# A change to a kernel

A Trainium2 kernel in raw Bass. Each change is traced through the code before it is run; then its result is given, and at the end why.

## The inputs

The reference program's inputs, by name, type and shape:

~~~text
x: float32 [16, 64, 256]
ctx_1024: float32 [16, 1601, 256]
L0_xattn_Wq: float32 [256, 256]
L0_xattn_bq: float32 [256]
L0_xattn_Wk: float32 [256, 256]
L0_xattn_bk: float32 [256]
L0_xattn_Wv: float32 [256, 256]
L0_xattn_bv: float32 [256]
L0_xattn_Wo: float32 [256, 256]
L0_xattn_bo: float32 [256]
L0_xattn_w1: float32 [64, 3]
L0_xattn_b1: float32 [64]
L0_xattn_w2: float32 [64, 64]
L0_xattn_b2: float32 [64]
L0_xattn_w3: float32 [1, 64]
L0_xattn_b3: float32 [1]
L0_attn_ln_g: float32 [256]
L0_attn_ln_b: float32 [256]
L0_attn_mix_w: float32 [256, 1, 3]
L0_attn_mix_b: float32 [256]
L0_attn_Wi: float32 [256, 256]
L0_attn_bi: float32 [256]
L0_attn_Wsin: float32 [256, 64]
L0_attn_bsin: float32 [64]
L0_attn_Wd: float32 [256, 64]
L0_attn_bd: float32 [64]
L0_attn_Wsel: float32 [256, 64]
L0_attn_bsel: float32 [64]
L0_attn_Wso: float32 [64, 256]
L0_attn_bso: float32 [256]
L0_attn_Wg: float32 [256, 256]
L0_attn_bg: float32 [256]
L0_attn_Wout: float32 [256, 256]
L0_attn_bout: float32 [256]
L0_ffn_w_gate: float32 [704, 256]
L0_ffn_w_up: float32 [704, 256]
L0_ffn_w_down: float32 [256, 704]
~~~

## The kernel

This version passes the check below. Parts that the changes do not touch are left out, as marked.

~~~python
from contextlib import ExitStack
import concourse.bass as bass
from concourse import mybir
ALU = mybir.AluOpType
ACT = mybir.ActivationFunctionType
AX = mybir.AxisListType
F32 = mybir.dt.float32
F32R = mybir.dt.float32r
I32 = mybir.dt.int32
P = 128
B = 16
SQ = 64
D = 256
DB = D // P
NTOK = B * SQ
TILES = NTOK // P
H = 16
HD = D // H
SK = 1601
NPAIR = H // 2
PPB = NPAIR // DB
QT4 = H // 4
TW = 4 * SQ
CH = [(0, 400), (400, 400), (800, 400), (1200, 401)]
NCH = len(CH)
CW = max(w for _, w in CH)
KTILES = (SK + P - 1) // P
KLAST = SK - (KTILES - 1) * P
GW = H // DB * SQ
S1U = NCH * NPAIR
S2U = KTILES * DB
VU = (KTILES + 1) // 2
DH = 64
SD = 64
FF = 704
FT = (FF + P - 1) // P
FLAST = FF - (FT - 1) * P
FC = FF // 2
QB = 16
EPS = 1e-5
NPR = 3
NKF = 2
LOG_T_MAX = 2.302585092994046
LOG_T_MIN = -LOG_T_MAX
STEPS = S1U
SQ_ACT = [u for u in range(S1U) if u % 4 == 3 or 1 <= u < 12]
SQ_DVE = [u for u in range(S1U) if u not in SQ_ACT]
HALF = P // 2
def before(u):
    return (u - 3, 0) if u >= 3 else ((S1U - 3, S1U - 2, S1U - 1)[(u + 1) % 3], 1)
PJ_PLAN = [(0, ("k", 4, 0)), (2, ("v", 4, 0)), (4, ("m", 0)), (6, ("m", 1)), (7, ("m", 2)), (8, ("k", 5, 0)),
           (10, ("v", 5, 0)), (12, ("k", 6, 0)), (14, ("v", 6, 0)), (16, ("k", 0, 1)), (18, ("v", 0, 1)),
           (20, ("k", 1, 1)), (22, ("v", 1, 1)), (24, ("k", 2, 1)), (26, ("v", 2, 1)), (28, ("k", 3, 1)),
           (30, ("v", 3, 1))]
N_M = sum(w[0] == "m" for _, w in PJ_PLAN)
N_OLD = sum(w[0] != "m" and w[-1] == 0 for _, w in PJ_PLAN)
N_NEW = len(PJ_PLAN) - N_M - N_OLD
CTX_AT = {3: (5, 0), 9: (6, 0), 13: (0, 1), 17: (1, 1), 21: (2, 1), 25: (3, 1), 29: (4, 1)}
UNTIL = [(lo + w - 1) // (2 * P) for lo, w in CH]
Q_AT = 12
MASK_AT = [13, 15]
Q_AT0, MASK_AT0 = 23, [25, 26]
S2_AT = [13 + v * 25 // (S2U - 1) for v in range(S2U)]
STATS_AT = [1, 3, 8, 9, 10]
W_AT, C_AT, GELU_AT = 2, 9, 5
DEN_AT = 9
FIN_AT = [10, 11]
Q2_AT = [10, 11]
COL = {}
for _n, _w in [("bq", 2), ("bk", 2), ("bv", 2), ("b1", 1), ("b2", 1), ("b3", 1), ("ln_g", 2), ("ln_b", 2),
               ("mix_w", 6), ("mix_b", 2), ("bi", 2), ("bsin", 1), ("bd", 1), ("bsel", 1), ("bso", 2), ("bg", 2)]:
    COL[_n] = sum(w for _, w in COL.values()), _w
NCOL = sum(w for _, w in COL.values())
CST = {"half": (0, 2), "par": (2, 2), "head": (4, QT4 * H)}
NCST = 4 + QT4 * H
QN = 10
WQ_CALLS = 6
WT_USES = 9
TL_USES = 15
NCONST, NLATE = 12, 8
SC_DIFF, SC_VAR, SC_CLIP, SC_Q2S, SC_N = 2, 11, 12, 17, 20
KS_N = 5
FIN_PV, FIN_N = 4, 7
SETUP_HALVES = 5
SETUP_MV = SETUP_LN = SETUP_HALVES + 2 * TILES
WQ_SLOT = {0: {2: 0, 8: 1, 14: 2, 20: 3}, 1: {10: 4, 16: 5}}
W_SLOT = {1: {8: 0, 11: 1, 14: 2, 17: 3, 20: 4, 23: 5}, 2: {8: 6, 11: 7, 14: 8}}
T_AT = {"wo": 12, "h_t": 18, "state": 21, "u": 23, "g": 25, "y": 27, "out": 29, "x_t": 36, "gate0": 38, "up0": 41,
        "gate1": 43, "up1": 46, "h_t0": 54, "h_t1": 56, "down": 58}
LN_AT = [14, 16, 31]
QUANT_AT = {LN_AT[2] + 1: (0, range(0, 5)), LN_AT[2] + 2: (0, range(5, 10)),
            **{T_AT["up1"] + 2 + i: (1, range(2 * i, 2 * i + 2)) for i in range(5)}}
TD_STEPS = ["x1a", "x1", "bn2", "ag2", "xin", "bn3", "base", "ag3", "h0", "c1g0", "c1g1", "c2g0", "c2g1", "c3g0",
            "c3g1", "dec", "dec2", "drive", "selh", "zero", "scan", "ss", "gg", "y0", "y1", "zm", "zt", "x2a", "x2",
            "bn4", "ag4", "xn4", "gate0", "up0", "gate1", "up1", "outs"]
TD = {n: i for i, n in enumerate(TD_STEPS)}
TD_N = len(TD_STEPS)
TA_STEPS = ["ht0", "ht1", "xst", "dec", "sel", "u0", "u1", "g0", "g1", "xq", "th0", "th1", "hq0", "hq1"]
TA = {n: i for i, n in enumerate(TA_STEPS)}
TA_N = len(TA_STEPS)
class Slot:
    def __init__(self, it, r, b=None):
        self.it, self.r, self.b = it, r, b
        self.first = 1 if b is None else 0
        self.par = r % 2
        self.tail = b is None or b >= 3
    def lin(self, k, c=0):
        return self.it * (2 * k) + (2 * k * self.first + k * self.r + c)
    def tile(self, k, c=0):
        return self.it * k + (c - k + k * self.first)
    def prev(self):
        if self.b is None:
            return Slot(self.it, self.r - 1)
        return Slot((self.b - 2) // 2, 1 + (self.b - 2) % 2, self.b - 1)
    def unit(self, step, lag):
        return (self, step - lag) if step >= lag else (self.prev(), STEPS + step - lag)
    def second(self, step, lag):
        at, s = (step - lag, self)
        if at < S2_AT[0]:
            at, s = STEPS + at, self.prev()
        return s, (S2_AT.index(at) if at in S2_AT else S2U)
    def td(self, name):
        return self.tile(TD_N, 1 if name is None else TD[name] + 2)
    def ta(self, name):
        return self.tile(TA_N, TA[name] + 1)
    def tl(self, use):
        return self.tile(TL_USES, use + 1)
    def qc(self, call):
        return self.tile(2 * QN, QN * (WQ_CALLS + call + 1))
    def q32(self, off):
        return self.it * 32 + 32 * ((self.r + off) // 2 + 1 + self.first)
    def loads(self, w, off):
        return self.it * (16 * VU) + 16 * (VU * self.first + (VU * (self.r + off) + w) // 2 + 1)
    def place(self, w, off):
        return (self.par + off + w) % NKF
    def q_at(self):
        return Q_AT0 if self.b == -1 else Q_AT
    def mask_at(self):
        return MASK_AT0 if self.b == -1 else MASK_AT
    def has(self, lo, hi):
        return self.b is None or lo <= self.b <= hi
    def pj(self, n):
        if self.b is None:
            return self.lin(N_M + N_OLD + N_NEW, N_NEW + N_OLD + N_NEW - (N_M + N_OLD + N_NEW) + n)
        full = N_M + N_OLD + N_NEW
        if self.b == -1:
            return n
        if self.b == 0:
            return N_NEW + n
        if self.b <= B - 1:
            return N_NEW + N_OLD + N_NEW + full * (self.b - 1) + n
        return N_NEW + N_OLD + N_NEW + full * (B - 2) + N_M + N_OLD + n
    def after(self, what):
        return next(use + 1 for _, use, w in self.plan() if w == what)
    def plan(self):
        got = []
        for step, what in PJ_PLAN:
            if what[0] == "m":
                ok = self.has(1, B)
            elif what[-1] == 0:
                ok = self.has(0, B - 1)
            else:
                ok = self.has(-1, B - 2)
            if ok:
                got.append((step, self.pj(len(got)), what))
        return got
def need(eng, sem, value):
    if isinstance(value, int) and value <= 0:
        return
    eng.wait_ge(sem, value)
def run(eng, slot):
    for b in (-1, 0, 1, 2):
        slot(Slot((b - 1) // 2, 1 + (b - 1) % 2, b))
    with eng.Fori(0, B // 2 - 2) as it:
        slot(Slot(it, 1))
        slot(Slot(it, 2))
    for b in range(B - 1, B + 3):
        slot(Slot((b - 1) // 2, 1 + (b - 1) % 2, b))
def build(nc, t, q_dram, out):
    ctx = ExitStack()
    with ctx:
        def sb(name, shape, dt=F32):
            return ctx.enter_context(nc.sbuf_tensor(name, shape, dt))
        def ps(name):
            return ctx.enter_context(nc.psum_tensor(name, [P, 512], F32))
        def sem(name):
            return ctx.enter_context(nc.semaphore(name))
# ... lines 188 to 192 left out
        wo = sb("wo", [P, DB, D])
        wkv = sb("wkv", [P, 2, 2, DB, D], F32R)
# ... lines 195 to 209 left out
        stage = sb("stage", [P, NKF, DB, 2 * P])
        cr = sb("cr", [P, NKF, 2, DB, 2 * P], F32R)
# ... lines 212 to 248 left out
        def part(n):
            taken[0] += n
            return late[:, taken[0] - n:taken[0]]
# ... lines 252 to 272 left out
        ctx_hi, ctx_lo = sem("ctx_hi"), sem("ctx_lo")
# ... lines 274 to 279 left out
        setup = sem("setup")
# ... lines 281 to 298 left out
        def col(name, k=0, n=P):
            return cols[0:n, COL[name][0] + k:COL[name][0] + k + 1]
        def cs(name, k=0):
            return cst[:, CST[name][0] + k:CST[name][0] + k + 1]
        block = ctx.enter_context(nc.Block())
        def span(start, size):
            return slice(start, start + size) if isinstance(start, int) else bass.ds(start, size)
        @block.sync
        def _(sp):
            def rowblocks(name):
                return t[name].rearrange("(c p) n -> p c n", p=P)
            sp.dma_start(xs[:, :, :], rowblocks("x")).then_inc(consts_in, 16)
            for w, n in ((wq, "wq"), (wk, "wk"), (wv, "wv"), (wo, "wo")):
                sp.dma_start(w[:, :, :], rowblocks(n)).then_inc(consts_in, 16)
            for w, n in ((ident, "ident"), (blockmask, "blockmask"), (cst, "cst"), (cols, "cols"),
                         (w2s, "w2"), (w3b, "w3b")):
                sp.dma_start(w[:, :], t[n]).then_inc(consts_in, 16)
            sp.dma_start(w1b[:, :, :], t["w1b"]).then_inc(consts_in, 16)
            def load_context(w, place, batch):
                lo = 2 * P * w
                n = min(2 * P, SK - lo)
                sp.dma_start(stage[:, place, :, 0:n], t["ctx"][batch, :, lo:lo + n]
                             .rearrange("a (c p) k -> p (a c) k", p=P)).then_inc(ctx_in[place], 16)
            for w in range(NKF):
                load_context(w, w, slice(0, 1))
# ... lines 324 to 326 left out
            def load_queries(par, start):
                for i in range(2):
                    sp.dma_start(qst[par][HALF * i:HALF * i + HALF, :, :],
                                 q_dram[:, span(start, SQ)].rearrange("(t p) n -> p t n", p=HALF)
                                 ).then_inc(q_in[par], 16)
            load_queries(0, 0)
            for w, n in ((gate_raw, "gate"), (up_raw, "up"), (down_raw, "down"), (wi, "wi"), (wg2, "wg2"),
                         (wout, "wout")):
                sp.dma_start(w[:, :, :], rowblocks(n)).then_inc(late_in, 16)
            sp.dma_start(wso[:, :], t["wso"]).then_inc(late_in, 16)
            sp.dma_start(wst[:, :, :, :].rearrange("p a c n -> p (a c) n"), rowblocks("wst")).then_inc(late_in, 16)
            def slot(s):
                if s.tail and s.r == 1:
                    need(sp, wt_out, WT_USES)
                    need(sp, td, s.td(None))
                    sp.dma_start(xt[:, :], t["x"][span(s.tile(P), P), :]).then_inc(xt_in, 16)
                for w in range(VU):
                    if s.b is None or -1 <= s.b <= B - 2:
# ... lines 345 to 348 left out
                        if s.b != -1 or w >= NKF:
                            need(sp, ctx_lo, s.lin(VU, VU + w - 1))
                            load_context(w, s.place(w, 1), span(s.lin(1, 1), 1))
                    if w == VU - 2 and s.tail and s.r == 2:
                        need(sp, td, s.td("outs"))
                        sp.dma_start(out[span(s.tile(P), P), :], outs[:, :]).then_inc(out_done, 16)
                if s.b == 2:
                    sp.wait_ge(wt_out, WT_USES)
                    sp.dma_start(rows[:, :, :], t["rows"]).then_inc(out_done, 16)
            run(sp, slot)
            sp.wait_ge(out_done, 16 * TILES + 16)
        @block.tensor
        def _(pe):
            pe.wait_ge(consts_in, 16 * NCONST)
            banks = [s1p[0], s1p[1], s1p[2], s2p[0]]
            for k in range(4):
                g, half = k % 2, k // 2
                pe.wait_ge(setup, SETUP_LN + 4 * (half + 1))
                for j in range(4):
                    mm = nc.tensor.transpose(banks[k][:, P * j:P * j + P], xn[:, 4 * half + j, P * g:P * g + P],
                                             ident[:, :])
                mm.then_inc(setup_pe, 1)
            for k in range(4):
                g, half = k % 2, k // 2
                pe.wait_ge(setup_act, 4)
                for d in range(DB):
                    mm = nc.tensor.matmul(banks[k][:, :], wq[:, d, P * g:P * g + P],
                                          xnt[:, d, 512 * half:512 * half + 512], start=(d == 0), stop=(d == DB - 1))
                mm.then_inc(setup_pe, 1)
            pe.wait_ge(setup_act, 8)
            def project(s, use, what):
                need(pe, pj_free, use)
                if what[0] == "m":
                    n = what[1]
                    if n == 0:
                        need(pe, sc, s.lin(SC_N, SC_VAR - SC_N))
                        for i in range(2):
                            for f in range(3):
                                mm = nc.tensor.matmul(pjp[0:DH, NPAIR * i:NPAIR * i + NPAIR], w1m[:, f, i, :],
                                                      feat[1 - s.par][:, f, :], start=(f == 0), stop=(f == 2))
                    elif n == 1:
                        mm = nc.tensor.matmul(pjp[:, 0:H], w2s[:, :], hid[:, 0, :], start=True, stop=True)
                    else:
                        mm = nc.tensor.matmul(pjp[:, 0:H], w3b[:, :], hid[:, 1, :], start=True, stop=True)
                else:
                    _, w, off = what
                    need(pe, ctx_lo, s.lin(VU, VU * off + w + 1))
                    parts = [(0, 0, 0), (0, 0, 1), (0, 1, 0), (0, 1, 1), (1, 0, 0), (1, 0, 1)]
                    c = cr[:, s.place(w, off), :, :, :]
                    if what[0] == "k":
                        n = 2 * P if w < VU - 1 else KLAST + KLAST % 2
                        for g in range(DB):
                            for cp, wp, d in parts:
                                mm = nc.tensor.matmul(pjp[:, 2 * P * g:2 * P * g + n], wkv[:, 0, wp, d, P * g:P * g + P],
                                                      c[:, cp, d, 0:n], start=(cp + wp + d == 0),
                                                      stop=((cp, d) == (1, 1)))
                    else:
                        for j in range(min(2, KTILES - 2 * w)):
                            m = P if 2 * w + j < KTILES - 1 else KLAST
                            for cp, wp, d in parts:
                                mm = nc.tensor.matmul(pjp[0:m, D * j:D * j + D], c[:, cp, d, P * j:P * j + m],
                                                      wkv[:, 1, wp, d, :], start=(cp + wp + d == 0),
                                                      stop=((cp, d) == (1, 1)))
                mm.then_inc(pj_full, 1)
            def scores(s, u):
# ... lines 414 to 418 left out
                if p == 0:
                    for done in (k_hi, k_lo, k_lo2):
                        need(pe, done, s.lin(VU, UNTIL[c] + 1))
                if u == (NCH - 1) * NPAIR:
                    need(pe, ks_ready, s.lin(KS_N, KS_N))
# ... lines 424 to 447 left out
            def probs(g, k):
                return acc[:, g, :] if k == 0 else pring[:, (DB * k + g - DB) % NPR, :]
# ... lines 450 to 462 left out
            def denominators(s):
                need(pe, p_added, s.lin(S2U - DB, -(S2U - DB)))
                for j in range(PPB):
                    for g in range(DB):
                        mm = nc.tensor.matmul(pvp[32 * j:32 * j + 32, 2 * P + P * g:2 * P + P * g + P], ones[:, :],
                                              acc[:, g, P * j:P * j + P], start=False, stop=True,
                                              skip_group_check=True)
                mm.then_inc(den_done, 1)
            def weights(use):
                if use == 0:
                    pe.wait_ge(late_in, 16 * NLATE)
                if use < 6:
                    raw = (gate_raw, up_raw)[use // 3]
                    pe.wait_ge(qc, QN * (2 * (use // 3) + (1 if use % 3 == 0 else 2)))
                    need(pe, wt_out, use)
                    k = use % 3
                    for d in range(DB):
                        for j in range(2):
                            mm = nc.tensor.transpose(tlp[:, 2 * P * d + P * j:2 * P * d + P * j + P],
                                                     raw[:, 2 * k + j, P * d:P * d + P], ident[:, :])
                else:
                    pe.wait_ge(qc, QN * 6)
                    need(pe, wt_out, use)
                    k = use - 6
                    for j in range(2):
                        m = min(P, FF - P * (2 * k + j))
                        for d in range(DB):
                            mm = nc.tensor.transpose(tlp[0:m, D * j + P * d:D * j + P * d + P],
                                                     down_raw[:, d, P * (2 * k + j):P * (2 * k + j) + m], ident[:, :])
                mm.then_inc(wt_full, 1)
            def tail(s, pos):
                def blocks(w, rhs, bias_free):
                    for g in range(DB):
                        for d in range(DB):
                            last = nc.tensor.matmul(tlp[:, P * g:P * g + P], w[:, d, P * g:P * g + P], rhs[:, d, :],
                                                    start=(d == 0), stop=(d == DB - 1))
                    return last
# ... lines 500 to 595 left out
        def _(act):
            banks = [s1p[0], s1p[1], s1p[2], s2p[0]]
            for k in range(4):
                g, half = k % 2, k // 2
                act.wait_ge(setup_pe, k + 1)
                nc.scalar.activation(xnt[:, g, 512 * half:512 * half + 512], banks[k][:, :],
                                     ACT.Identity).then_inc(setup_act, 1)
            act.wait_ge(setup, SETUP_HALVES)
            for k in range(4):
                g, half = k % 2, k // 2
# ... lines 606 to 608 left out
            def project(s, use, what):
                if what[0] == "v" or what == ("m", 2):
                    return
                need(act, pj_full, use + 1)
                if what[0] == "m":
                    n = what[1]
                    nc.scalar.activation(hid[:, n, :], pjp[0:DH, 0:H], ACT.Gelu,
                                         bias=col("b1" if n == 0 else "b2", 0, DH)).then_inc(pj_free, 1)
                    return
                _, w, off = what
                m = 2 * P if w < VU - 1 else KLAST
                if w == 0:
                    need(act, ks_ready, s.lin(KS_N, KS_N))
                for done in (k_lo, k_lo2):
                    need(act, done, s.lin(VU, VU * off + w + 1 - NKF))
                for g in range(DB):
                    mm = nc.scalar.activation(kf[:, s.place(w, off), g, 0:m], pjp[:, 2 * P * g:2 * P * g + m],
                                              ACT.Identity, bias=col("bk", g), accum_out=ksum[:, g, w:w + 1])
                mm.then_inc(pj_free, 1)
            def split_context(s, w, off):
                need(act, ctx_in[s.place(w, off)], s.loads(w, off))
                if w < NKF:
                    need(act, pj_full, s.after(("v", VU + w - NKF, 0)) if s.has(0, B) else 0)
                elif ("v", w - NKF, off) in [what for _, _, what in s.plan()]:
                    need(act, pj_full, s.after(("v", w - NKF, off)))
                else:
                    need(act, pj_full, s.prev().after(("v", w - NKF, 1)))
                nc.scalar.activation(cr[:, s.place(w, off), 0, :, :], stage[:, s.place(w, off), :, :],
                                     ACT.Identity).then_inc(ctx_hi, 1)
            def exp1(s, u):
                c, p = u // NPAIR, u % NPAIR
                w = CH[c][1]
                need(act, s1_max, s.lin(S1U, u + 1))
                was, back = before(u)
                if was in SQ_DVE:
                    need(act, s1_sq, s.lin(len(SQ_DVE), SQ_DVE.index(was) + 1 - len(SQ_DVE) * back))
                else:
                    need(act, s1_sqa, s.lin(len(SQ_ACT), SQ_ACT.index(was) + 1 - len(SQ_ACT) * back))
                nc.scalar.activation(ering[:, u % 3, 0:w], s1p[u % 3][:, 0:w], ACT.Exp,
                                     bias=negm[s.par][:, p, c:c + 1],
                                     accum_out=s1c[s.par][:, p, c:c + 1]).then_inc(s1_exp, 1)
            def squares(s, u):
                c, p = u // NPAIR, u % NPAIR
                e = ering[:, u % 3, 0:CH[c][1]]
                need(act, s1_exp, s.lin(S1U, u + 1))
                nc.scalar.activation(e, e, ACT.Square, accum_out=s2c[s.par][:, p, c:c + 1]).then_inc(s1_sqa, 1)
            def exp2(s, v):
                k, g = v // DB, v % DB
                m = P if k < KTILES - 1 else KLAST
                need(act, s2_full, s.lin(S2U, v + 1 - S2U))
                if k == 0:
                    need(act, den_done, s.lin(1, -1))
                    dst = acc[:, g, :]
                else:
                    need(act, p_added, s.lin(S2U - DB, v - DB - NPR + 1 - (S2U - DB)))
                    need(act, pv_done, s.lin(S2U, (v - NPR if v - NPR >= DB else v - NPR - DB) + 1 - S2U))
                    dst = pring[0:m, (v - DB) % NPR, :]
                nc.scalar.activation(dst, s2p[v % 2][0:m, :], ACT.Exp).then_inc(s2_exp, 1)
            def weights(use):
                act.wait_ge(wt_full, use + 1)
                if use < 6:
                    dst = (gate_t, up_t)[use // 3]
                    lo = 2 * P * (use % 3)
                    w = min(2 * P, FF - lo)
                    nc.scalar.activation(dst[:, :, lo:lo + w],
                                         tlp[:, :].rearrange("p (d n) -> p d n", d=DB)[:, :, 0:w],
                                         ACT.Identity).then_inc(wt_out, 1)
                elif use < 8:
                    k = 2 * (use - 6)
                    nc.scalar.activation(down_t[:, k:k + 2, :].rearrange("p a b -> p (a b)"), tlp[:, :],
                                         ACT.Identity).then_inc(wt_out, 1)
                else:
                    nc.scalar.activation(down_t[:, 4, :], tlp[:, 0:D], ACT.Identity)
                    nc.scalar.activation(down_t[0:FLAST, 5, :], tlp[0:FLAST, D:2 * D],
                                         ACT.Identity).then_inc(wt_out, 1)
            def tail(s, pos):
# ... lines 685 to 714 left out
                elif pos == T_AT["h_t0"] + 1:
                    need(act, tl_full, s.tl(12))
                    nc.scalar.activation(hqt[:, 0:4, :].rearrange("p a b -> p (a b)"), tlp[:, :],
                                         ACT.Identity).then_inc(ta, 1)
                elif pos == T_AT["h_t1"] + 1:
                    need(act, tl_full, s.tl(13))
                    nc.scalar.activation(hqt[:, 4, :], tlp[:, 0:P], ACT.Identity)
                    nc.scalar.activation(hqt[0:FLAST, 5, :], tlp[0:FLAST, P:2 * P], ACT.Identity).then_inc(ta, 1)
            def slot(s):
                plan = {step: (use, what) for step, use, what in s.plan()}
                for step in range(STEPS):
# ... lines 726 to 740 left out
                    if s_.has(0, B - 1) and u in SQ_ACT:
                        squares(s_, u)
                    s_, at = s.unit(step, 1)
                    uses = {step_: (use, what) for step_, use, what in s_.plan() if what[0] == "k"}
                    if at in uses:
                        project(s_, *uses[at])
                    if step in CTX_AT and s.has(*((-1, B - 2) if CTX_AT[step][1] else (0, B - 1))):
                        split_context(s, *CTX_AT[step])
                    if s.b in W_SLOT and step - 1 in W_SLOT[s.b]:
                        weights(W_SLOT[s.b][step - 1])
# ... lines 751 to 754 left out
            run(act, slot)
        @block.gpsimd
        def _(pool):
            nc.gpsimd.memset(powh[:, :], -0.5)
            nc.gpsimd.memset(epst[:, :], EPS).then_inc(setup_pool, 1)
            pool.wait_ge(setup_pool, 1)
            pool.wait_ge(setup, SETUP_MV)
            nc.gpsimd.tensor_tensor(rstd[:, :], mv[:, :, 1], epst[:, :], ALU.add).then_inc(setup_pool, 1)
            pool.wait_ge(setup_pool, 2)
            nc.gpsimd.tensor_tensor(rstd[:, :], rstd[:, :], powh[:, :], ALU.pow).then_inc(setup_pool, 1)
            def slot(s):
                for step in range(STEPS):
                    if step == Q2_AT[0] and s.has(1, B):
                        need(pool, sc, s.lin(SC_N, 0))
                        need(pool, s2_full, s.lin(S2U, -S2U))
                        nc.gpsimd.tensor_tensor(shift[:, :, :], ident[:, :].unsqueeze(1).to_broadcast([P, NPAIR, P]),
                                                r8[:, 2, :].unsqueeze(2).to_broadcast([P, NPAIR, P]),
                                                ALU.mult).then_inc(q2_pool, 1)
                    if step == Q2_AT[1] and s.has(1, B):
                        nc.gpsimd.tensor_tensor(
                            q2bd[:, 1, :, :].rearrange("p t (h q) -> p t h q", h=4),
                            q_lo[:, :, :].bitcast(F32).unsqueeze(2).to_broadcast([P, QT4, 4, SQ]),
                            blockmask[:, :].unsqueeze(1).unsqueeze(3)
                            .to_broadcast([P, QT4, 4, SQ]), ALU.mult).then_inc(q2_pool, 1)
                    if step in s.mask_at() and s.has(-1, B - 2):
                        part = s.mask_at().index(step)
                        need(pool, s1_full, s.lin(S1U, 0))
                        need(pool, q_split, s.lin(2, 3 + part))
                        nc.gpsimd.tensor_tensor(
                            qbd[1 - s.par][:, part, :, :].rearrange("p t (h q) -> p t h q", h=4),
                            (q_hi, q_lo)[part][:, :, :].bitcast(F32).unsqueeze(2).to_broadcast([P, QT4, 4, SQ]),
                            blockmask[:, :].unsqueeze(1).unsqueeze(3)
                            .to_broadcast([P, QT4, 4, SQ]), ALU.mult).then_inc(qbd_ready, 1)
                    s_, v = s.second(step, 2)
                    if s_.has(1, B) and DB <= v < S2U:
                        k, g = v // DB, v % DB
                        m = P if k < KTILES - 1 else KLAST
                        need(pool, s2_exp, s_.lin(S2U, v + 1 - S2U))
                        if k == 1:
                            need(pool, pv_done, s_.lin(S2U, v - 1 - S2U))
                        else:
                            need(pool, p_added, s_.lin(S2U - DB, v - 3 - (S2U - DB)))
                        a = acc[0:m, g, :]
                        nc.gpsimd.tensor_tensor(a, a, pring[0:m, (v - DB) % NPR, :], ALU.add).then_inc(p_added, 1)
                    s_, at = s.unit(step, 2)
                    for at_, use, what in s_.plan():
                        if at_ == at and what[0] == "k":
                            _, w, off = what
                            lo = 2 * P * w
                            m = min(2 * P, SK - lo)
                            k = kst[(s_.par + off) % 2]
                            need(pool, k_hi, s_.lin(VU, VU * off + w + 1))
                            if s.tail and s.r == 1:
                                need(pool, tg, s.tile(6, 2 * sum(at < step for at in LN_AT)))
                            if s.has(1, B):
                                need(pool, q2_pool, s.lin(2, sum(at <= step for at in Q2_AT) - 2))
                            if s.has(-1, B - 2):
                                need(pool, qbd_ready, s.lin(2, 2 + sum(at <= step for at in s.mask_at())))
                            if s.has(1, B):
                                n1, n2 = (sum(at + 2 <= k for at in S2_AT[DB:]) for k in (step, STEPS + step))
                                need(pool, p_added, s.lin(S2U - DB, n1 + n2 - 2 * (S2U - DB)))
                            nc.gpsimd.tensor_tensor(k[HALF:P, 0::2, lo:lo + m],
                                                    kf[0:HALF, s_.place(w, off), :, 0:m],
                                                    k[0:HALF, 0::2, lo:lo + m].bitcast(F32),
                                                    ALU.subtract).then_inc(k_lo, 1)
                            need(pool, k_lo, s_.lin(VU, VU * off + w + 1))
                    pos = step + STEPS * (s.r - 1)
                    if s.tail and pos in LN_AT:
                        n = LN_AT.index(pos)
                        need(pool, td, s.td(("ag2", "ag3", "ag4")[n]))
                        nc.gpsimd.tensor_tensor(rstd[:, n:n + 1], mv[:, n, 1:2], epst[:, 0:1],
                                                ALU.add).then_inc(tg, 1)
                        need(pool, tg, s.tile(6, 2 * n + 1))
                        nc.gpsimd.tensor_tensor(rstd[:, n:n + 1], rstd[:, n:n + 1], powh[:, 0:1],
                                                ALU.pow).then_inc(tg, 1)
            run(pool, slot)
        @block.vector
        def _(dve):
            class Chain:
                def __init__(self, sem_, base):
                    self.sem, self.base, self.n = sem_, base, 0
                def __call__(self, ins, wait=True):
                    ins.then_inc(self.sem, 1)
                    self.n += 1
                    if wait:
                        dve.wait_ge(self.sem, self.base + self.n)
            c = Chain(setup, 0)
            nc.vector.memset(idle[:, :], 0.0).then_inc(td, 1)
            c(nc.vector.memset(ones[:, :], 1.0), False)
            dve.wait_ge(consts_in, 16 * NCONST)
            c(nc.vector.tensor_scalar(ones_r[:, :], ident[:, :], 0.0, 1.0, ALU.mult, ALU.add), False)
# ... lines 846 to 848 left out
            assert c.n == SETUP_HALVES
            for tt in range(TILES):
                c(nc.vector.bn_stats(bns[:, tt, :], xs[:, tt, :]), False)
            dve.wait_ge(setup, c.n)
            for tt in range(TILES):
                c(nc.vector.bn_aggr(mv[:, tt, :], bns[:, tt, :]), False)
            assert c.n == SETUP_MV
            dve.wait_ge(setup, c.n)
            dve.wait_ge(setup_pool, 3)
            assert c.n == SETUP_LN
            for tt in range(TILES):
                c(nc.vector.tensor_scalar(xn[:, tt, :], xs[:, tt, :], mv[:, tt, 0:1], rstd[:, tt:tt + 1], ALU.subtract,
                                          ALU.mult), False)
            for i, w in enumerate((wk, wv)):
                c(nc.vector.tensor_copy(wkv[:, i, 0, :, :], w[:, :, :]))
                c(nc.vector.tensor_tensor(wkv[:, i, 1, :, :], w[:, :, :], wkv[:, i, 0, :, :].bitcast(F32),
                                          ALU.subtract), False)
            for f, k in enumerate((1.0 / (SQ * SK), -1.0 / SQ, 1.0 / SQ)):
                for i in range(2):
                    c(nc.vector.tensor_scalar(w1m[:, f, i, :], w1b[:, f, :], cst[:, i:i + 1], k, ALU.mult, ALU.mult),
                      False)
            dve.wait_ge(setup, c.n)
            def quantize(v, nb, idx, ops=range(QN)):
                n = nb * QB
# ... lines 873 to 875 left out
                def wide(x):
                    return x.unsqueeze(2).to_broadcast([P, nb, QB])
                for op in ops:
                    if op > 0:
                        dve.wait_ge(qc, idx + op)
                    if op == 0:
                        ins = nc.vector.tensor_reduce(am, v, AX.X, ALU.max, apply_absolute_value=True)
                    elif op == 1:
                        ins = nc.vector.tensor_scalar(scale, am, 1.0 / 6.0, 1e-12, ALU.mult, ALU.max)
                    elif op == 2:
                        ins = nc.vector.reciprocal(inv, scale)
# ... lines 887 to 893 left out
                    elif op == 6:
                        ins = nc.vector.tensor_scalar(m, m, 1.0, 1.5 * 2.0 ** 22, ALU.max, ALU.mult)
                    elif op == 7:
                        ins = nc.vector.tensor_tensor(qa[:, 0:n], qa[:, 0:n], m, ALU.add)
                    elif op == 8:
                        ins = nc.vector.tensor_tensor(qa[:, 0:n], qa[:, 0:n], m, ALU.subtract)
                    else:
                        ins = nc.vector.tensor_tensor(v, a, wide(scale), ALU.mult)
                    ins.then_inc(qc, 1)
            def blocks16(v):
                return v.rearrange("p (a b) -> p a b", b=QB)
            def weights(call):
                if call == 0:
                    dve.wait_ge(late_in, 16 * NLATE)
                else:
                    dve.wait_ge(qc, QN * call)
                if call < 4:
                    raw = (gate_raw, up_raw)[call // 2]
                    k = 3 * (call % 2)
                    v = raw[:, k:k + 3, :].rearrange("p a b -> p (a b)")
                else:
                    v = down_raw[:, call - 4, :]
                quantize(blocks16(v), v.shape[1] // QB, QN * call)
            def split_queries(s):
                need(dve, q_in[1 - s.par], s.q32(1))
                need(dve, qbd_ready, s.lin(2, 2))
                if s.has(1, B):
                    need(dve, q2_pool, s.lin(2, 0))
                q = Chain(q_split, s.lin(2, 2))
                q(nc.vector.tensor_copy(q_hi[:, :, :], qst[1 - s.par][:, :, :]))
                q(nc.vector.tensor_tensor(q_lo[:, :, :], qst[1 - s.par][:, :, :], q_hi[:, :, :].bitcast(F32),
                                          ALU.subtract), False)
            def maxima(s, u):
                ch, p = u // NPAIR, u % NPAIR
                w = CH[ch][1]
                need(dve, s1_full, s.lin(S1U, u + 1))
                if ch == NCH - 1:
                    nc.vector.tensor_copy(feat[s.par][:, 0, p:p + 1], s1p[u % 3][:, w:w + 1])
                nc.vector.tensor_reduce(negm[s.par][:, p, ch:ch + 1], s1p[u % 3][:, 0:w], AX.X, ALU.max,
                                        negate=True).then_inc(s1_max, 1)
            def squares(s, u):
                ch, p = u // NPAIR, u % NPAIR
                e = ering[:, u % 3, 0:CH[ch][1]]
                need(dve, s1_exp, s.lin(S1U, u + 1))
                nc.vector.tensor_tensor_reduce(e, e, e, 1.0, 0.0, ALU.mult, ALU.add,
                                               s2c[s.par][:, p, ch:ch + 1]).then_inc(s1_sq, 1)
# ... lines 940 to 942 left out
                def wide(x):
                    return x.unsqueeze(2).to_broadcast([P, NPAIR, NCH])
# ... lines 945 to 1001 left out
            def project(s, use, what):
                if what[0] == "v":
                    _, w, off = what
                    need(dve, pj_full, use + 1)
                    dst = vt[(s.par + off) % 2]
                    if w < VU - 1:
                        nc.vector.tensor_copy(dst[:, 2 * w:2 * w + 2, :].rearrange("p a b -> p (a b)"),
                                              pjp[:, :]).then_inc(pj_free, 1)
                    else:
                        nc.vector.tensor_copy(dst[0:KLAST, KTILES - 1, :], pjp[0:KLAST, 0:D]).then_inc(pj_free, 1)
                elif what[0] == "k":
                    _, w, off = what
                    lo = 2 * P * w
                    m = min(2 * P, SK - lo)
                    k = kst[(s.par + off) % 2]
                    f = kf[:, s.place(w, off), :, 0:m]
                    need(dve, pj_free, use + 1)
                    for i in range(2):
                        half = slice(HALF * i, HALF * i + HALF)
                        last = nc.vector.tensor_copy(k[half, i::2, lo:lo + m], f[half, :, :])
                    last.then_inc(k_hi, 1)
                    need(dve, k_hi, s.lin(VU, VU * off + w + 1))
                    nc.vector.tensor_tensor(k[0:HALF, 1::2, lo:lo + m], f[HALF:P, :, :],
                                            k[HALF:P, 1::2, lo:lo + m].bitcast(F32),
                                            ALU.subtract).then_inc(k_lo2, 1)
                    if w == VU - 1:
                        c = Chain(ks_ready, s.lin(KS_N, 0))
                        c(nc.vector.tensor_reduce(ksf[:, :], ksum[:, :, :], AX.X, ALU.add))
                        for i in range(2):
                            half = slice(HALF * i, HALF * i + HALF)
                            c(nc.vector.tensor_copy(k[half, i::2, SK], ksf[half, :]), i == 1)
                        for i in range(2):
                            half = slice(HALF * i, HALF * i + HALF)
                            other = slice(HALF * (1 - i), HALF * (1 - i) + HALF)
                            c(nc.vector.tensor_tensor(k[other, i::2, SK], ksf[half, :],
                                                      k[half, i::2, SK].bitcast(F32), ALU.subtract), False)
                        assert c.n == KS_N
            def finish(s, part):
                if part == 1:
                    return divide(s)
                c = Chain(fin_c, s.lin(FIN_N, -2 * FIN_N))
                pv = pvp[:, 0:2 * P].rearrange("p (g i q) -> p g i q", g=DB, i=2)
                dn = pvp[:, 2 * P:4 * P].rearrange("p (g i q) -> p g i q", g=DB, i=2)
                need(dve, den_done, s.lin(1, -1))
                c(nc.vector.tensor_scalar(fin[:, 0, :, :], dn[:, :, 0, :], cst[:, 2:3], None, ALU.mult), False)
                c(nc.vector.tensor_scalar(fin[:, 1, :, :], pv[:, :, 0, :], cst[:, 2:3], None, ALU.mult))
                c(nc.vector.scalar_tensor_tensor(out=fin[:, 0, :, :], in0=dn[:, :, 1, :], scalar=cst[:, 3:4],
                                                 in1=fin[:, 0, :, :], op0=ALU.mult, op1=ALU.add), False)
                c(nc.vector.scalar_tensor_tensor(out=fin[:, 1, :, :], in0=pv[:, :, 1, :], scalar=cst[:, 3:4],
                                                 in1=fin[:, 1, :, :], op0=ALU.mult, op1=ALU.add))
                assert c.n == FIN_PV
            def divide(s):
                c = Chain(fin_c, s.lin(FIN_N, FIN_PV - 2 * FIN_N))
                c(nc.vector.reciprocal(fin[:, 0, :, :], fin[:, 0, :, :]))
                c(nc.vector.tensor_tensor(fin[:, 1, :, :], fin[:, 1, :, :], fin[:, 0, :, :], ALU.mult))
                bv = cols[:, COL["bv"][0]:COL["bv"][0] + DB].unsqueeze(2).to_broadcast([P, DB, SQ])
                c(nc.vector.tensor_tensor(attnt[:, :, SQ * s.par:SQ * s.par + SQ], fin[:, 1, :, :], bv, ALU.add), False)
                assert FIN_PV + c.n == FIN_N
            def tail(s, pos):
                def chain(first):
                    return Chain(td, s.tile(TD_N, TD[first] + 1))
                if pos == T_AT["wo"] + 1:
                    need(dve, tl_full, s.tl(0))
                    need(dve, xt_in, s.tile(16, 16))
                    need(dve, out_done, s.tile(16, 16))
# ... lines 1067 to 1072 left out
                elif pos == LN_AT[0] + 1:
                    need(dve, tg, s.tile(6, 2))
# ... lines 1075 to 1080 left out
                elif pos == LN_AT[1] + 1:
                    need(dve, tg, s.tile(6, 4))
# ... lines 1083 to 1086 left out
                elif pos == T_AT["h_t"] + 2:
# ... lines 1088 to 1090 left out
                    for k, tap in enumerate((1, 0, 2)):
                        for g in range(DB):
# ... lines 1093 to 1097 left out
                            else:
                                if g == 0:
                                    dve.wait_ge(td, c.base + c.n)
                                c(nc.vector.scalar_tensor_tensor(out=dst, in0=src, scalar=w, in1=dst, op0=ALU.mult,
                                                                 op1=ALU.add), False)
                elif pos == T_AT["state"] + 2:
                    need(dve, ta, s.ta("sel"))
                    c = chain("dec")
# ... lines 1106 to 1117 left out
                elif pos == T_AT["y"] + 1:
# ... lines 1119 to 1121 left out
                    for g in range(DB):
                        c(nc.vector.scalar_tensor_tensor(out=zt[:, g, :], in0=tlp[:, P * g:P * g + P],
                                                         scalar=col("bso", g), in1=ut[:, g, :], op0=ALU.add,
                                                         op1=ALU.subtract), g == DB - 1)
                    c(nc.vector.tensor_tensor(zt[:, :, :], zt[:, :, :], gt[:, :, :], ALU.mult))
                    c(nc.vector.tensor_tensor(zt[:, :, :], zt[:, :, :], ut[:, :, :], ALU.add), False)
# ... lines 1128 to 1135 left out
                elif pos == LN_AT[2] + 1:
                    need(dve, tg, s.tile(6, 6))
                    need(dve, td, s.td("ag4"))
                    c = chain("xn4")
                    c(nc.vector.tensor_scalar(xn4[:, :], x2[:, :], mv[:, 2, 0:1], rstd[:, 2:3], ALU.subtract, ALU.mult))
                elif pos in (T_AT["gate0"] + 2, T_AT["gate1"] + 2):
                    k = 0 if pos == T_AT["gate0"] + 2 else 1
                    need(dve, ta, s.ta(("th0", "th1")[k]))
                    c = chain(("gate0", "gate1")[k])
                    c(nc.vector.scalar_tensor_tensor(out=hb[:, FC * k:FC * k + FC], in0=th[:, :], scalar=1.0,
                                                     in1=tlp[:, 0:FC], op0=ALU.add, op1=ALU.mult))
                elif pos in (T_AT["up0"] + 1, T_AT["up1"] + 1):
                    k = 0 if pos == T_AT["up0"] + 1 else 1
                    need(dve, tl_full, s.tl(9 + 2 * k))
                    c = chain(("up0", "up1")[k])
                    h_ = hb[:, FC * k:FC * k + FC]
                    c(nc.vector.scalar_tensor_tensor(out=h_, in0=h_, scalar=0.5, in1=tlp[:, 0:FC], op0=ALU.mult,
                                                     op1=ALU.mult))
                elif pos == T_AT["down"] + 1:
                    need(dve, tl_full, s.tl(14))
                    c = chain("outs")
                    c(nc.vector.tensor_tensor(outs[:, :], tlp[:, 0:D], x2[:, :], ALU.add), False)
                if pos in QUANT_AT:
                    call, ops = QUANT_AT[pos]
                    v = (xn4, hb)[call]
                    if ops[0] == 0:
                        need(dve, td, s.td(("xn4", "up1")[call]))
                    quantize(blocks16(v[:, :]), v.shape[1] // QB, s.tile(2 * QN, QN * (WQ_CALLS + call)), ops)
            def slot(s):
                for step in range(STEPS):
                    s_, at = s.unit(step, 1)
                    for at_, use, what in s_.plan():
                        if at_ == at and what[0] == "v":
                            project(s_, use, what)
                    if s.has(0, B - 1):
                        maxima(s, step)
                    s_, u = s.unit(step, 2)
                    if s_.has(0, B - 1) and u in SQ_DVE:
                        squares(s_, u)
                    s_, at = s.unit(step, 2)
                    for at_, use, what in s_.plan():
                        if at_ == at and what[0] == "k":
                            project(s_, use, what)
                    if s.has(1, B) and step in STATS_AT:
                        statistics(s, STATS_AT.index(step))
                    if s.has(2, B + 1) and step in FIN_AT:
                        finish(s, FIN_AT.index(step))
                    if step == s.q_at() and s.has(-1, B - 2):
                        split_queries(s)
                    if step - 1 in CTX_AT and s.has(*((-1, B - 2) if CTX_AT[step - 1][1] else (0, B - 1))):
                        w, off = CTX_AT[step - 1]
                        need(dve, ctx_hi, s.lin(VU, VU * off + w + 1))
                        c = cr[:, s.place(w, off), :, :, :]
                        nc.vector.tensor_tensor(c[:, 1, :, :], stage[:, s.place(w, off), :, :],
                                                c[:, 0, :, :].bitcast(F32), ALU.subtract).then_inc(ctx_lo, 1)
                    if s.b in WQ_SLOT and step in WQ_SLOT[s.b]:
                        weights(WQ_SLOT[s.b][step])
                    if s.tail:
                        tail(s, step + STEPS * (s.r - 1))
                if s.b == 2:
                    dve.wait_ge(wt_out, WT_USES)
                    nc.vector.memset(ht[:, :, :, :], 0.0).then_inc(ht_zero, 1)
                    dve.wait_ge(ht_zero, 1)
            run(dve, slot)
def kernel(**inputs):
    import numpy as np
    import concourse.bacc as bacc
    from concourse.bass_utils import run_bass_kernel_spmd
    arrays = layout(inputs, np)
    nc = bacc.Bacc("TRN2", target_bir_lowering=False, num_devices=1)
    t = {n: nc.dram_tensor(f"in_{n}", a.shape, mybir.dt.from_np(a.dtype), kind="ExternalInput").ap()
         for n, a in arrays.items()}
    q_dram = nc.dram_tensor("q_dram", (D, NTOK), F32, kind="Internal").ap()
    out = nc.dram_tensor("out_y", (NTOK, D), F32, kind="ExternalOutput").ap()
    build(nc, t, q_dram, out)
    r = run_bass_kernel_spmd(nc, [{f"in_{n}": a for n, a in arrays.items()}], core_ids=[0])
    return r.results[0]["out_y"].reshape(B, SQ, D)
def layout(inputs, np):
    v = {n: np.asarray(a) for n, a in inputs.items()}
    x_, a_ = "L0_xattn_", "L0_attn_"
    def c(a):
        return np.ascontiguousarray(a)
    def column(a):
        a = a.reshape(-1)
        if a.size == 1:
            return np.broadcast_to(a.reshape(1, 1), (P, 1))
        if a.size < P:
            return np.concatenate([a, np.zeros(P - a.size, a.dtype)]).reshape(P, 1)
        return a.reshape(-1, P).T
# ... lines 1225 to 1236 left out
    return {
        "x": c(v["x"].reshape(NTOK, D)),
        "ctx": c(v["ctx_1024"].transpose(0, 2, 1)),
        "wq": c(v[x_ + "Wq"].T), "wk": c(v[x_ + "Wk"].T), "wv": c(v[x_ + "Wv"].T), "wo": c(v[x_ + "Wo"].T),
        "w1b": c(np.broadcast_to(v[x_ + "w1"].T, (P, 3, DH))),
        "w2": c(np.concatenate([v[x_ + "w2"].T, np.zeros((DH, P - DH), np.float32)], axis=1)),
# ... lines 1243 to 1247 left out
        "up": c(np.concatenate([v["L0_ffn_w_up"], np.zeros((FT * P - FF, D), np.float32)])),
        "down": c(v["L0_ffn_w_down"]),
        "cols": c(np.concatenate([mix if n == "mix_w" else column(v[vec[n]]) for n in COL], axis=1)),
        "ident": np.eye(P, dtype=np.float32),
# ... lines 1252 to 1255 left out
~~~

## The check

Each version is built for the chip and then run in the instruction-level simulator with its race detector on. The run must end, and the outputs must be finite and agree with the reference within bounds. A version can fail by a data race, a semaphore race, a deadlock, NaN or inf, wrong values, a read of memory that it has not written, or a refusal by the build. The simulator fills memory that was never written with NaN and refuses most reads of bytes that still belong to an earlier tile. The race detector takes semaphore waits and drains, with what follows from them, as order. Queue order serves between TensorE's matmuls and transposes, except in the row-tile case below; on another engine it does not order a compute instruction's write after an earlier compute instruction's read, whatever the distance. It also counts as data races, when nothing orders them, two engines on one PSUM bank and 32-partition quadrant, reads included; two matmuls from different row tiles of one tiling mode into one bank and quadrant; and two Pool instructions in which different Q7 cores both read or both write the same 16 partitions, the cores being counted from each operand's start partition. A wait on an engine's compute instruction covers its earlier compute instructions. Most reads of SBUF or PSUM bytes last written under another tensor's name are refused, padding included.

## Change 1, to the kernel above

~~~diff
--- before.py
+++ after.py
@@ -55,7 +55,7 @@
 N_M = sum(w[0] == "m" for _, w in PJ_PLAN)
 N_OLD = sum(w[0] != "m" and w[-1] == 0 for _, w in PJ_PLAN)
 N_NEW = len(PJ_PLAN) - N_M - N_OLD
-CTX_AT = {3: (5, 0), 9: (6, 0), 13: (0, 1), 17: (1, 1), 21: (2, 1), 25: (3, 1), 29: (4, 1)}
+CTX_AT = {3: (5, 0), 4: (6, 0), 13: (0, 1), 17: (1, 1), 21: (2, 1), 25: (3, 1), 29: (4, 1)}
 UNTIL = [(lo + w - 1) // (2 * P) for lo, w in CH]
 Q_AT = 12
 MASK_AT = [13, 15]
@@ -64,7 +64,7 @@
 STATS_AT = [1, 3, 8, 9, 10]
 W_AT, C_AT, GELU_AT = 2, 9, 5
 DEN_AT = 9
-FIN_AT = [10, 11]
+FIN_AT = [11, 12]
 Q2_AT = [10, 11]
 COL = {}
 for _n, _w in [("bq", 2), ("bk", 2), ("bv", 2), ("b1", 1), ("b2", 1), ("b3", 1), ("ln_g", 2), ("ln_b", 2),
@@ -85,9 +85,9 @@
 SETUP_MV = SETUP_LN = SETUP_HALVES + 2 * TILES
 WQ_SLOT = {0: {2: 0, 8: 1, 14: 2, 20: 3}, 1: {10: 4, 16: 5}}
 W_SLOT = {1: {8: 0, 11: 1, 14: 2, 17: 3, 20: 4, 23: 5}, 2: {8: 6, 11: 7, 14: 8}}
-T_AT = {"wo": 12, "h_t": 18, "state": 21, "u": 23, "g": 25, "y": 27, "out": 29, "x_t": 36, "gate0": 38, "up0": 41,
-        "gate1": 43, "up1": 46, "h_t0": 54, "h_t1": 56, "down": 58}
-LN_AT = [14, 16, 31]
+T_AT = {"wo": 13, "h_t": 19, "state": 22, "u": 24, "g": 26, "y": 28, "out": 30, "x_t": 37, "gate0": 39, "up0": 42,
+        "gate1": 44, "up1": 47, "h_t0": 55, "h_t1": 57, "down": 59}
+LN_AT = [15, 17, 32]
 QUANT_AT = {LN_AT[2] + 1: (0, range(0, 5)), LN_AT[2] + 2: (0, range(5, 10)),
             **{T_AT["up1"] + 2 + i: (1, range(2 * i, 2 * i + 2)) for i in range(5)}}
 TD_STEPS = ["x1a", "x1", "bn2", "ag2", "xin", "bn3", "base", "ag3", "h0", "c1g0", "c1g1", "c2g0", "c2g1", "c3g0",
@@ -804,6 +804,9 @@
                             m = min(2 * P, SK - lo)
                             k = kst[(s_.par + off) % 2]
                             need(pool, k_hi, s_.lin(VU, VU * off + w + 1))
+                            n1 = [VU * off + w + 1 for at, (w, off) in CTX_AT.items()
+                                  if at + 1 < step and s.has(-1, B - 2 if off else B - 1)]
+                            need(pool, ctx_lo, s.lin(VU, max(n1, default=5)))
                             if s.tail and s.r == 1:
                                 need(pool, tg, s.tile(6, 2 * sum(at < step for at in LN_AT)))
                             if s.has(1, B):
@@ -818,6 +821,12 @@
                                                     k[0:HALF, 0::2, lo:lo + m].bitcast(F32),
                                                     ALU.subtract).then_inc(k_lo, 1)
                             need(pool, k_lo, s_.lin(VU, VU * off + w + 1))
+                    if step - 1 in CTX_AT and s.has(*((-1, B - 2) if CTX_AT[step - 1][1] else (0, B - 1))):
+                        w, off = CTX_AT[step - 1]
+                        need(pool, ctx_hi, s.lin(VU, VU * off + w + 1))
+                        c = cr[:, s.place(w, off), :, :, :]
+                        nc.gpsimd.tensor_tensor(c[:, 1, :, :], stage[:, s.place(w, off), :, :],
+                                                c[:, 0, :, :].bitcast(F32), ALU.subtract).then_inc(ctx_lo, 1)
                     pos = step + STEPS * (s.r - 1)
                     if s.tail and pos in LN_AT:
                         n = LN_AT.index(pos)
@@ -1182,12 +1191,6 @@
                         finish(s, FIN_AT.index(step))
                     if step == s.q_at() and s.has(-1, B - 2):
                         split_queries(s)
-                    if step - 1 in CTX_AT and s.has(*((-1, B - 2) if CTX_AT[step - 1][1] else (0, B - 1))):
-                        w, off = CTX_AT[step - 1]
-                        need(dve, ctx_hi, s.lin(VU, VU * off + w + 1))
-                        c = cr[:, s.place(w, off), :, :, :]
-                        nc.vector.tensor_tensor(c[:, 1, :, :], stage[:, s.place(w, off), :, :],
-                                                c[:, 0, :, :].bitcast(F32), ALU.subtract).then_inc(ctx_lo, 1)
                     if s.b in WQ_SLOT and step in WQ_SLOT[s.b]:
                         weights(WQ_SLOT[s.b][step])
                     if s.tail:
~~~

### Trace

1. Hunks in order.
 - CTX_AT: the split of context piece (6,0) moves from step 9 to 4 (`stage`, `cr`, ctx_hi, ctx_lo).
 - FIN_AT goes from 10, 11 to 11, 12 (`fin`, `pvp`, `attnt`, fin_c).
 - T_AT and LN_AT move up by one, QUANT_AT following (tl_full, td, ta, tg, qc).
 - Pool's key block gains a wait on ctx_lo.
 - Pool gains the low-half split of the context.
 - The Vector engine loses that split with its wait on ctx_hi.

2. Counting. For explicit b, `first` is 0 and `lin(k, c)` is k·b + c: b=0 has it=-1, r=2, so -14+14+c. In the loop, it=0, r=1 gives 14+7+c = 21+c, which is b=3. The loop covers b=3 to 14.

3. Does the early (6,0) split find its data? ACT at step 4 quotes `need(act, pj_full, s.after(("v", w - NKF, off)))`, here v4, planned on PE at step 2. PE needs pj_free from k4, which ACT gives at step 1, earlier in its own queue. `cr` place is (par+6)%2 = par, and v4 is the last reader there. The load of w=6 waits for `s.lin(VU, VU + w - 1)`, 12 relative to the previous slot, which is piece (4,1), split on Pool at step 30 of that slot. SP may first wait for td "outs", which the Vector engine issues at pos 60, step 28 of an r=2 slot. Nothing there looks forward to step 4 of the next slot, so ACT gets through.

4. Later readers. k5 at step 8 needs ctx_lo 6 and k6 at step 12 needs 7; Pool issues those at steps 4 and 5. Piece (0,1) waits for v5 (step 10) and (1,1) for v6 (step 14), split at 13 and 17. The order of `w` values in the ctx_lo count is unchanged: 5, 6, then 0 to 4 of the next batch.

5. The moved subtraction. It waits `need(pool, ctx_hi, s.lin(VU, VU * off + w + 1))`. That covers ACT's write of the high half and, through ACT's wait on pj_full, PE's earlier reads of the low half. The next ACT write to `cr` waits for a projection that itself waited on ctx_lo, so Pool's read of the high half is ordered too. SP refills `stage` only after ctx_lo, which also follows ACT's read through ctx_hi. All ctx_lo increments that show now come from Pool alone. Operands are SBUF, shapes [128, 2, 256]; no PSUM is touched, which the Trainium skill forbids to GpSimd. Columns past 65 of piece 6 in `stage` come from the earlier full load there.

6. Pool's cores. The key block writes partitions 64–127 through an output operand that starts at 64, so core 0 writes 64–79, while the new split, whose output starts at 0, has core 4 write them. The Trainium skill says consecutive Pool instructions do not synchronise the cores; a wait is needed. The block now builds `n1` from `at + 1 < step`. Pool places the split after the key block, at step `at + 1`.
 - Step 2: the list is empty, default 5; at b=0 that is 5, the five pieces split in slot -1.
 - Step 10: pieces (5,0), (6,0), so 7.
 - Step 14: 7, as (0,1) follows the block.
 - Step 18: 8; step 22: 9; step 26: 10; step 30: 11.
 Each equals exactly the splits already issued. Afterwards `need(pool, k_lo, ...)` closes the other direction before the split in the same step.

7. Can the new wait ask for a count never reached? At b=-1 the filter `s.has(-1, ...)` admits the off=0 pieces although they are not split: 6 and 7 become -1 and 0. Its first key block is step 18, where the maximum is 8, count 1, issued at step 14. At b=15, step 2 wants 110, given by slot 14; steps 10 and 14 want 112, the total. At b=16 the default would want 117, above 112. But key entries end at step 12 of slot 15, and its last key block falls at step 14, so slot 16 emits no such wait.

8. Does Pool blocking on ctx_hi close a cycle? S2_AT is one unit a step, from 13 to 38. ACT's exp2 of v needs p_added v-4, additions through unit v-3, and Pool's lag is 2. The call lines of exp2 in ACT's `slot` are left out; with a lag of one step, ACT at step 3 handles v=21 and needs unit 18, which Pool does at step 1. Pool stands at step 4 by then. No cycle shows.

9. LN_AT[2] is now 32, so it runs at step 0 of the r=2 slot. The tg wait in the key block exists only under `s.r == 1`, where 32 < step never holds. Is the pow at step 0 unordered with the key block at step 2? The Vector engine at pos 33, step 1, has `need(dve, tg, s.tile(6, 6))`. Its k4 copies, at step 2, come after and raise k_hi, on which Pool's block waits. The chain orders them. At steps 18 and later of r=1 the sum is 2, so tg 4 covers 15 and 17.

10. Tail positions otherwise move together. Pool LN at 15, 17, 32 follows Vector td steps at 14, 16, 31; the Vector engine answers at 16, 18, 33. At step 18 Pool's key block waits for k_hi, which the Vector engine issues before its tail code of that step, and the tail then waits for tg from Pool's step 17. The last position is 60, below 64. `s.tile` is alike in both slots of a tile, so crossing 32 leaves the counts right.

11. FIN_AT. Denominators stay at step 9, `divide` writes `attnt` at 12, "wo" runs at 13. fin_c counts do not depend on the step. PE's waits on fin_c are left out and not guessed at. The first new-batch unit starts at step 13, after part 0 at step 11.

12. The Vector engine's removed ctx_hi wait. What else rode on it? Squares wait s1_exp, keys wait pj_free, maxima wait s1_full each step; each names its own producer. PE through ctx_lo also lost an implied Vector completion, but pjp reuse uses pj_free and `scores` uses k_hi, k_lo, k_lo2. Some `scores` and `statistics` lines are unseen.

13. Weighing: no fault follows from the printed lines. The riskiest new access is Pool's split write to `cr` beside the key block's shifted cores, closed by `need(pool, ctx_lo, s.lin(VU, max(n1, default=5)))`; next is the LN step at 32, closed by k_hi. The forecast is a pass, with residual doubt in the unseen lines.

Verdict before the run: it passes the check (chance of passing: 80 in 100).

### Result

The version failed with a data race.

~~~text
RaceCondition: Single-core race (core 0)
READ(wkv) without proper synchronization with prior op WRITE(wkv) which is DVE instruction #31, but this READ is only synchronized with DVE instructions through #30.
Prior Instruction I-8318 : DVE TensorCopy out=[dt.float32r@wkv_set:[[2048, 128], [1, 512]]] in=[dt.float32@pring_set:[[1536, 128], [1, 512]]]  update:S[setup]++1
Current Instruction I-353 :  PE Matmult wait:S[ctx_lo]>=1 out=[dt.float32@pjp_set:[[512, 128], [1, 256]]] in=[dt.float32r@cr_set:[[2048, 128], [1, 256]], dt.float32r@wkv_set:[[2048, 128], [1, 128]]] start_tensor_calc=True stop_tensor_calc=False tile_size=(128, 128) tile_position=(0, 0) 
~~~

## Trying a fix

The current line is the tensor engine's `project` matmul for the first context piece: it waits on ctx_lo>=1 and reads `wkv`. The prior line is Vector instruction #31, the `tensor_copy` of `wk` into `wkv`. Before the slots the tensor engine waits at most for `SETUP_LN + 4 * 2`, 29 setup increments. With the `idle` memset, which raises td, that is Vector instruction #30, the last `xn`. Formerly ctx_lo came from the Vector queue behind all of setup. Moving the context subtraction to Pool removed that cover. Four `wkv` writes and six `w1m` writes follow count 29, so a repair must wait for 39, `SETUP_LN + TILES + 10`. One wait before the slots covers both tensors, including `w1m` in projection m0; a wait in Pool's split would cover them only indirectly.

~~~diff
--- before.py
+++ after.py
@@ -377,4 +377,5 @@
                 mm.then_inc(setup_pe, 1)
             pe.wait_ge(setup_act, 8)
+            pe.wait_ge(setup, SETUP_LN + TILES + 10)
             def project(s, use, what):
                 need(pe, pj_free, use)
~~~

The wait orders every `wkv` and `w1m` write before the first projection. The Vector engine reaches count 39 without waiting for the tensor engine after the `xn` writes, so no cycle arises. The count is 21, 8, 4 and 6. The remaining risk is a second order that the Vector engine's ctx_lo carried into left-out tensor lines, or a left-out fin_c wait tied to the old steps; the printed lines show neither. Chance of passing: 77 in 100.

The patched version passed the check.

The run confirms that the race on `wkv` is closed and that the new wait is reached without deadlock; the patched version was not run on a chip. It cures the fault but orders more than needed. The last six of the 39 counts are the `w1m` writes. Projection m0 already has them through `need(pe, pj_free, use)`, which counts the Vector engine's earlier v copies. The first projection therefore waits for six writes that it does not read. The try's sentence that a repair must wait for 39 is too strict: a wait for 33, the last `wkv` write, would have been enough.

## Why change 1 failed

The rule is that a wait on an engine's compute instruction covers only the engine that raises the semaphore, with that engine's earlier compute instructions and whatever it had itself waited for. While the Vector engine raised `ctx_lo`, the first wait on it in `project` covered all of that engine's setup as well. Pool has itself waited only for `setup` at `SETUP_MV`, 21, before its first split. ACT, on which Pool waits, adds nothing printed beyond what the transposes had waited for.

On a chip the hazard is real, since the Trainium skill's architecture page says engines run in parallel and order only through semaphores. Setup work ahead of PE's read may usually let the copies finish first; not run.

The trace in hindsight. Step 12 went wrong. It put the right question, noting that "PE through ctx_lo also lost an implied Vector completion", then closed it with "pjp reuse uses pj_free and `scores` uses k_hi, k_lo, k_lo2". That lists PSUM and key ordering and leaves out the other operands of `project`.

The printed matmul names one, `wkv[:, 0, wp, d, P * g:P * g + P]`, and its writers stand in the Vector setup after the `xn` loop. Counting there gives `setup` 30 to 33 for them, past PE's own wait, before any run.

Step 5 observed that all visible `ctx_lo` increments now come from Pool but followed only `cr` and `stage`. Step 13's claim that no fault follows from the printed lines is therefore false; the patched version needed only one more wait. The slot counts in steps 2 and 7 and the unit count in step 8 hold on recount.

To carry over. When a semaphore's increments move to another engine, list for every waiter all operands it reads or writes after that wait, one-time setup tensors included, and check that some remaining order still covers each earlier access that conflicts with them, whether by the old engine or among whatever it had itself waited for.
